# A change to a kernel

A Trainium2 kernel in raw Bass. Each change is traced through the code before it is run; then its result is given, and at the end why.

## The inputs

From the reference program:

~~~python
kernel_name = 'mk_adaln_attn_ffn_d1_seqx_r4_608ff7'
~~~

The reference program's inputs, by name, type and shape:

~~~text
x: float32 [64, 64, 512]
itok_B_0_7: int32 [64]
itok_B_0_6: int32 [64]
L0_cond_weights: float32 [8, 64, 64]
L0_attn_Wq: float32 [512, 2048]
L0_attn_Wk: float32 [512, 2048]
L0_attn_Wv: float32 [512, 2048]
L0_attn_Wb: float32 [512, 16]
L0_attn_bb: float32 [16]
L0_attn_Wg: float32 [512, 2048]
L0_attn_Wo: float32 [2048, 512]
L0_attn_qconv_w: float32 [2048, 4]
L0_attn_qconv_b: float32 [2048]
L0_attn_kconv_w: float32 [2048, 4]
L0_attn_kconv_b: float32 [2048]
L0_attn_qn_w: float32 [128]
L0_attn_qn_b: float32 [128]
L0_attn_kn_w: float32 [128]
L0_attn_kn_b: float32 [128]
L0_cond2_W: float32 [512, 512]
L0_cond2_A: float32 [8, 16, 512]
L0_cond2_Bm: float32 [8, 512, 16]
L0_cond2_scalings: float32 [8]
L0_ffn_weight: float32 [512, 512]
L0_ffn_bias: float32 [512]
~~~

## The kernel

This version passes the check below. Parts that the changes do not touch are left out, as marked.

~~~python
from contextlib import ExitStack
import concourse.bass as bass
from concourse import mybir
F32 = mybir.dt.float32
F32R = mybir.dt.float32r
BF16 = mybir.dt.bfloat16
I32 = mybir.dt.int32
ALU = mybir.AluOpType
ACT = mybir.ActivationFunctionType
AX = mybir.AxisListType
P = 128
LN_EPS = 1e-5
FFN_EPS = 1e-8
QB = 127.0
ROUND = 1.5 * 2.0**23
SPLIT_ORDER = [("o", 0), ("o", 1), ("o", 2), ("o", 3), ("q", 1), ("k", 1), ("g", 1), ("v", 0), ("v", 1),
# ... lines 17 to 23 stand in the diff
    H = Wb.shape[1]
    DK = Wq.shape[1] // H
    KC = D // P
    TOK = B * L
    GROUP = 1024
    HALF = 512
    GROUPS = TOK // GROUP
    TILES = GROUP // P
    HT = HALF // P
    ROWS = GROUP // L
    HROWS = HALF // L
    SET = 4
    SETS = H // SET
    UNITS = SET * 2
# ... lines 38 to 45 left out
               for n, w in (("q", Wq), ("k", Wk), ("g", Wg))}
    wv_parts = Wv.rearrange("(k p) (s c) -> s k p c", p=P, s=SETS)
# ... lines 48 to 53 stand in the diff
            return ctx.enter_context(nc.sbuf_tensor(name, shape, dt))
        def bank(name):
# ... lines 56 to 60 left out
        og_hi, og_lo = sb("og_hi", [P, SET, GROUP], F32R), sb("og_lo", [P, SET, GROUP], F32R)
        acc = sb("acc", [P, TILES, D])
        w_hi = {n: sb(f"w{n}_hi", [P, KC, P], F32R) for n in "qkg"}
        w_lo = {n: sb(f"w{n}_lo", [P, KC, P], F32R) for n in "qkg"}
# ... lines 65 to 72 stand in the diff
        ident_bf = sb("ident_bf", [P, P], BF16)
# ... lines 74 to 80 stand in the diff
        bb_col = sb("bb_col", [H, 1])
        ad_scale = sb("ad_scale", [P, B])
        subj_row = sb("subj_row", [1, B], I32)
        cond_pair = sb("cond_pair", [P, TILES, P])
        beta_tok = sb("beta_tok", [P, TILES, H])
# ... lines 86 to 127 stand in the diff
            return (g * SETS + s) * n + (k + begins_at.get(name, 0))
        def of_group(name, g, n, k):
            return g * n + (k + begins_at.get(name, 0))
# ... lines 131 to 150 left out
            eng.sem_inc(S["passed"], 1)
# ... lines 152 to 156 left out
        def _(sp):
# ... lines 158 to 167 left out
            for i, (cw, cb) in enumerate(((qconv_w, qconv_b), (kconv_w, kconv_b))):
                for s in range(SETS):
                    sp.dma_start(conv_tab[:, s, i, :, 0:4], cw.rearrange("(s j p) t -> s p j t", s=SETS, p=P)[s]
                                 ).then_inc(S["setup_in"], 16)
                    sp.dma_start(conv_tab[:, s, i, :, 4:5], cb.rearrange("(s j p o) -> s p j o", s=SETS, p=P, o=1)[s]
                                 ).then_inc(S["setup_in"], 16)
            for n, w, b in (("q", qn_w, qn_b), ("k", kn_w, kn_b)):
# ... lines 175 to 181 stand in the diff
            sp.dma_start(v[:, 3, 64:65], scalings.rearrange("(n o u) -> n o u", o=1, u=1).broadcast_to([NAD, RANK, 1])
                         ).then_inc(S["setup_in"], 16)
            sp.wait_ge(S["setup_ev"], 4)
            for t in range(KC):
                sp.dma_start(w2t_rows[t * P:(t + 1) * P, :], og_src[:, t, :]).then_inc(S["w2t_out"], 16)
            sp.wait_ge(S["setup_act"], 4)
# ... lines 188 to 198 stand in the diff
                sp.dma_start(raw_slot(name, c), set_src(name, j, 0)).then_inc(S[f"raw_in{c % RAW_SLOTS}"], 16)
            with sp.Fori(0, GROUPS) as g:
                sp.wait_ge(S["pv"], of_set("pv", g, 0, UNITS, 0))
# ... lines 202 to 211 left out
                for u in range(2):
                    sp.wait_ge(S["keep_done"], of_group("keep_done", g, 4, 2 * u + 2))
                    sp.dma_start(keep_rows[:, bass.ds(g * GROUP + u * HALF, HALF)], r["qk"[u]][0:H, :]
                                 ).then_inc(S["keep_out"], 16)
                with sp.Fori(0, SETS) as s:
                    nxt = (s + 1) % SETS
# ... lines 218 to 231 stand in the diff
                                     ).then_inc(S[f"raw_in{(NFIRST + c) % RAW_SLOTS}"], 16)
                for c in range(KC):
# ... lines 234 to 239 stand in the diff
            for i in range(2):
                sp.wait_ge(S[f"out_done{i}"], 16 * GROUPS * TILES // 2)
        @block.gpsimd
        def _(pool):
# ... lines 244 to 270 left out
            with pool.Fori(0, GROUPS) as g:
                with pool.Fori(0, SETS) as s:
# ... lines 273 to 278 left out
                    def split_next(first, last):
                        for c in range(first, last):
# ... lines 281 to 286 left out
                            else:
                                used = 2 * j if j else UNITS
# ... lines 289 to 294 stand in the diff
                            nc.gpsimd.tensor_scalar(r[x_][:], r[x_][:], ln[x_][:, 2:3], ln[x_][:, 1:2],
                                                    ALU.mult, ALU.add).then_inc(S[f"aff_{x_}"], 1)
# ... lines 297 to 315 stand in the diff
                    split("o", c, block_no(g, SETS, c + 1), NFIRST + c, slot_loads(g, SETS, c))
                for i in range(TILES):
                    pool.wait_ge(S["scaled"], of_group("scaled", g, TILES, i + 1))
                    t = gt[i % 2]
                    nc.gpsimd.tensor_tensor(t[:], t[:], bias_b[:], ALU.add).then_inc(S["out_ready"], 1)
                    pool.wait_ge(S["out_ready"], of_group("out_ready", g, TILES, i + 1))
                    nc.gpsimd.tensor_tensor(t[:], t[:], acc[:, i, :], ALU.add).then_inc(S["bias_added"], 1)
        @block.vector
        def _(dve):
            raise_own(dve, "dve")
            count = [0]
            def step(ins):
                count[0] += 1
                ins.then_inc(S["setup_dve"], 1)
                dve.wait_ge(S["setup_dve"], count[0])
# ... lines 331 to 352 left out
            for t in range(KC):
                f = acc[:, KC + t, :]
                step(V.tensor_scalar(f, f, st[:, 6, t:t + 1], ROUND, ALU.mult, ALU.add))
            for t in range(KC):
# ... lines 357 to 371 stand in the diff
            dve.wait_ge(S["setup_pe"], 10)
            for t in range(KC):
                V.tensor_copy(tern[:, :, t * P:(t + 1) * P],
                              h_banks[t][:].bitcast(BF16)[:, 0:D].rearrange("p (k c) -> p k c", k=KC)
# ... lines 376 to 378 left out
            with dve.Fori(0, GROUPS) as g:
# ... lines 380 to 383 left out
                for u in range(2):
                    dve.wait_ge(S["beta_done"], of_group("beta_done", g, 2, u + 1))
                    row = r["qk"[u]][0:H, :]
                    V.tensor_scalar(row, y["qk"[u]][0:H, :], -1.0, 1.0, ALU.mult, ALU.add).then_inc(S["keep_done"], 1)
                    dve.wait_ge(S["keep_done"], of_group("keep_done", g, 4, 2 * u + 1))
                    V.memset(rows8(row)[:, :, 0:1], 0.0).then_inc(S["keep_done"], 1)
                dve.wait_ge(S["beta_t"], of_group("beta_t", g, 1, 1))
                V.tensor_copy(beta_tok[:].rearrange("p i h -> p (i h)"), m0[:, 0:TILES * H]).then_inc(S["beta_tok_done"], 1)
                with dve.Fori(0, SETS) as s:
# ... lines 393 to 407 stand in the diff
                        yy, pp = rows8(y[x_][:]), rows8(pj[x_][:])
                        for k in range(1, 4):
# ... lines 410 to 418 left out
                    def evacuate_v(i):
                        dve.wait_ge(S["v_mm"], of_set("v_mm", g, s, TILES, i + 1))
                        if i == 0:
                            dve.wait_ge(S["pv"], of_set("pv", g, s, UNITS, 0))
                            dve.wait_ge(S["beta_tok_done"], of_group("beta_tok_done", g, 1, 1))
                        bt = beta_tok[:, i, bass.ds(s * SET, SET)].rearrange("p (h o) -> p h o", o=1).broadcast_to([P, SET, P])
                        V.tensor_tensor(v[:, i, :].rearrange("p (h c) -> p h c", h=SET),
                                        gen[i % 2][:].rearrange("p (h c) -> p h c", h=SET), bt, ALU.mult
                                        ).then_inc(S["v_ev"], 1)
                    def weigh(n):
                        dve.wait_ge(S["scores"], of_set("scores", g, s, UNITS, n + 1))
# ... lines 430 to 436 stand in the diff
                        dve.wait_ge(S["gated"], of_set("gated", g, s, UNITS, n + 1))
                        V.tensor_tensor(t[:], m1[:], t[:], ALU.mult).then_inc(S["og_done"], 1)
                        dve.wait_ge(S["og_done"], of_set("og_done", g, s, UNITS, n + 1))
                        V.tensor_copy(hi, t[:]).then_inc(S["oghi_done"], 1)
                        dve.wait_ge(S["oghi_done"], of_set("oghi_done", g, s, UNITS, n + 1))
                        V.tensor_tensor(lo, t[:], hi.bitcast(F32), ALU.subtract).then_inc(S["oglo_done"], 1)
                    def scan(n):
                        dve.wait_ge(S[f"keep_in{n % 2}"], of_set(f"keep_in{n % 2}", g, s, UNITS // 2 * 16, 16 * (n // 2 + 1)))
                        dve.wait_ge(S["pv"], of_set("pv", g, s, UNITS, n))
                        V.tensor_tensor_scan(decay[:], keep[:, n % 2, :], ident4[:].rearrange("p a b -> p (a b)"),
                                             0.0, ALU.mult, ALU.add).then_inc(S["scanned"], 1)
                    def accumulate(i):
                        dve.wait_ge(S["o_mm"], of_set("o_mm", g, s, TILES, i + 1))
                        if i == 0:
                            dve.wait_ge(S["acc_in"], of_group("acc_in", g, 16 * TILES, 16 * TILES))
# ... lines 452 to 459 stand in the diff
                        silu_lo("k", n)
# ... lines 461 to 473 stand in the diff
                    for i in range(HT, TILES):
                        accumulate(i)
# ... lines 476 to 491 left out
                def quantize(u):
# ... lines 493 to 515 left out
                    for i in range(HT):
                        no = HT * u + i
                        a = r["q"] if i % 2 else r["k"]
                        V.tensor_scalar(a[:], h_banks[i][:], st[:, 7, i:i + 1], QB, ALU.mult, ALU.min).then_inc(S["qa"], 1)
                        dve.wait_ge(S["qa"], of_group("qa", g, TILES, no + 1))
                        V.tensor_scalar(a[:], a[:], -QB, ROUND, ALU.max, ALU.add).then_inc(S["qb"], 1)
# ... lines 522 to 537 stand in the diff
                quantize(0)
                scale_out(0)
# ... lines 540 to 543 left out
        def _(act):
            raise_own(act, "act")
            A = nc.scalar
# ... lines 547 to 550 left out
            with act.Fori(0, GROUPS) as g:
# ... lines 552 to 555 left out
                for u in range(2):
                    act.wait_ge(S["z_mm"], of_group("z_mm", g, 2, u + 1))
                    A.activation(y["qk"[u]][0:H, :], h_banks[2 + u][0:H, :], ACT.Sigmoid, bias=bb_col[:]
                                 ).then_inc(S["beta_done"], 1)
                with act.Fori(0, SETS) as s:
# ... lines 561 to 577 stand in the diff
                                     bias=conv[:, i, j, 4:5]).then_inc(S[f"tap0_{x_}"], 1)
                    def silus(x_, n):
                        act.wait_ge(S[f"tap_{x_}"], of_set(f"tap_{x_}", g, s, UNITS * 3, 3 * n + 3))
                        A.activation(s_hi[x_][:], y[x_][:], ACT.Silu).then_inc(S[f"shi_{x_}"], 1)
                        act.wait_ge(S[f"shi_{x_}"], of_set(f"shi_{x_}", g, s, UNITS, n + 1))
# ... lines 583 to 604 stand in the diff
                    for i in range(HT * u, HT * u + HT):
                        act.wait_ge(S["x2_t"], of_group("x2_t", g, TILES, i + 1))
                        A.activation(og_hi[:, :, i * P:(i + 1) * P], gen[i % 2][:].rearrange("p (k c) -> p k c", k=KC),
                                     ACT.Identity).then_inc(S["x2_hi"], 1)
                def row_stats(u):
# ... lines 610 to 618 left out
                    A.activation(st[:, 3, :], st[:, 2, :], ACT.Abs_reciprocal_sqrt).then_inc(S["seed"], 1)
                def turned(u):
                    for i in range(HT):
                        no = HT * u + i
# ... lines 623 to 630 stand in the diff
                turned(0)
                row_stats(1)
                turned(1)
        @block.tensor
        def _(pe):
            raise_own(pe, "pe")
            T = nc.tensor
            def three(psum, pairs, start=True, stop=True):
                last = None
                for n, (lh, ll, rh, rl) in enumerate(pairs):
                    for m, (a, b) in enumerate(((lh, rh), (lh, rl), (ll, rh))):
                        last = T.matmul(psum, a, b, start=start and n == 0 and m == 0,
                                        stop=stop and n == len(pairs) - 1 and m == 2)
                return last
            pe.wait_ge(S["setup_in"], 16 * SETUP_LOADS)
            pe.wait_ge(S["setup_dve"], 7)
            for k in range(KC):
# ... lines 648 to 651 left out
                for t in range(KC):
                    mm = T.transpose(gen[k % 2][:, t * P:(t + 1) * P], acc[:, t, k * P:(k + 1) * P], ident[:])
                mm.then_inc(S["setup_pe"], 1)
            for k in range(KC):
                mm = T.transpose(m0[:, k * P:(k + 1) * P], v[:, 0, k * P:(k + 1) * P], ident[:])
            mm.then_inc(S["setup_pe"], 1)
            for k in range(KC):
                mm = T.transpose(m1[:, k * P:(k + 1) * P], v[:, 1, k * P:(k + 1) * P], ident[:])
# ... lines 660 to 666 stand in the diff
                mm.then_inc(S["setup_pe"], 1)
            pe.wait_ge(S["setup_ev"], 8)
            pe.wait_ge(S["setup_dve"], SETUP_DVE)
            with pe.Fori(0, GROUPS) as g:
                pe.wait_ge(S["cond_in"], of_group("cond_in", g, 16 * ROWS, 16 * ROWS))
                pe.wait_ge(S["xqt_ev"], of_group("xqt_ev", g, TILES, 0))
                for i in range(TILES):
# ... lines 674 to 676 left out
                    for k in range(KC):
                        mm = T.matmul(gen[i % 2][:, k * P:(k + 1) * P], v[:, i, k * P:(k + 1) * P],
                                      cond_pair[:, i, :], start=True, stop=True)
                    mm.then_inc(S["ht_mm"], 1)
                for u in range(2):
                    pe.wait_ge(S["ht_lo_done"], of_group("ht_lo_done", g, TILES, HT * (u + 1)))
                    pe.wait_ge(S["quant"], of_group("quant", g, TILES, 0))
                    cols = slice(u * HALF, (u + 1) * HALF)
                    three(h_banks[2 + u][:], [(wb_hi[:, k, :], wb_lo[:, k, :], ht_hi[:, k, cols], ht_lo[:, k, cols])
                                              for k in range(KC)]).then_inc(S["z_mm"], 1)
                for u in range(2):
# ... lines 688 to 691 left out
                    for i in range(HT):
                        no = HT * u + i
                        mm = T.transpose(m0[:, no * H:(no + 1) * H], y["qk"[u]][0:H, i * P:(i + 1) * P],
                                         ident[0:H, 0:H])
                mm.then_inc(S["beta_t"], 1)
                with pe.Fori(0, SETS) as s:
                    def variance(n):
# ... lines 699 to 709 stand in the diff
                            c = SPLIT_ORDER.index((x_, j)) + 1 if j else {"q": -2, "k": -1, "g": 0}[x_]
                            pe.wait_ge(S["w_split"], block_no(g, s, c))
                        if x_ == "q":
                            pe.wait_ge(S["gated"], of_set("gated", g, s, UNITS, n))
                        elif x_ == "k":
                            pe.wait_ge(S["tap_k"], of_set("tap_k", g, s, UNITS * 3, 3 * n))
                        else:
                            pe.wait_ge(S["tap_q"], of_set("tap_q", g, s, UNITS * 3, 3 * n + 3))
                        three(pj[x_][:], [(w_hi[x_][:, k, :], w_lo[x_][:, k, :], ht_hi[:, k, cols], ht_lo[:, k, cols])
                                          for k in range(KC)]).then_inc(S[f"proj_{x_}"], 1)
                    def values(i):
                        if i == 0:
                            pe.wait_ge(S["w_split"], block_no(g, s, -3))
                        if i < 2:
                            pe.wait_ge(S["acc_done"], of_set("acc_done", g, s, TILES, 0))
                        else:
                            pe.wait_ge(S["v_ev"], of_set("v_ev", g, s, TILES, i - 1))
                        cols = slice(i * P, (i + 1) * P)
                        three(gen[i % 2][:], [(ht_hi[:, k, cols], ht_lo[:, k, cols], w_hi["v"][:, k, :], w_lo["v"][:, k, :])
# ... lines 729 to 735 stand in the diff
                        T.matmul(cen[x_][:], center[:], s_lo[x_][:], start=False, stop=True).then_inc(S[f"cen_{x_}"], 1)
# ... lines 737 to 748 stand in the diff
                            mm = T.matmul(m1[:, cols], v[:, HT * (n % 2) + i, (n // 2) * P:(n // 2 + 1) * P],
                                          decay[:, cols], start=True, stop=True)
                        mm.then_inc(S["pv"], 1)
                    def project_out(i):
                        if i == 0:
                            pe.wait_ge(S["w_split"], block_no(g, s, 4))
                        if i % HT == 0:
                            pe.wait_ge(S["oglo_done"], of_set("oglo_done", g, s, UNITS, UNITS - 1 + i // HT))
                        if i < 2:
                            pe.wait_ge(S["v_ev"], of_set("v_ev", g, s, TILES, TILES))
                        else:
                            pe.wait_ge(S["acc_done"], of_set("acc_done", g, s, TILES, i - 1))
                        cols = slice(i * P, (i + 1) * P)
# ... lines 762 to 784 stand in the diff
                    for i in range(HT, TILES):
                        project_out(i)
                def turn_x2(u):
                    for i in range(HT * u, HT * u + HT):
# ... lines 789 to 792 left out
                        for k in range(KC):
                            mm = T.transpose(gen[i % 2][:, k * P:(k + 1) * P], acc[:, i, k * P:(k + 1) * P], ident[:])
                        mm.then_inc(S["x2_t"], 1)
# ... lines 796 to 802 stand in the diff
                def dense(u):
                    if u == 0:
                        pe.wait_ge(S["w_split"], block_no(g, SETS, KC))
                        pe.wait_ge(S["gated"], of_set("gated", g, SETS, UNITS, 0))
                    for i in range(HT):
# ... lines 808 to 810 left out
                        cols = slice(u * HALF + i * P, u * HALF + (i + 1) * P)
# ... lines 812 to 814 left out
                    for i in range(HT):
                        cols = slice(i * P, (i + 1) * P)
                        three(h_banks[i][:], [(s_hi["q"][:, cols], s_lo["q"][:, cols], b_hi[:], b_lo[:])],
                              start=False).then_inc(S["h_mm"], 1)
                def ffn(u):
                    def turn(i):
                        no = HT * u + i
                        pe.wait_ge(S["quant"], of_group("quant", g, TILES, no + 1))
                        pe.wait_ge(S["x2_lo"], of_group("x2_lo", g, TILES, TILES))
                        if no >= 2:
# ... lines 825 to 831 stand in the diff
                        pe.wait_ge(S["xqt_ev"], of_group("xqt_ev", g, TILES, no + 1))
# ... lines 833 to 839 stand in the diff
                    for i in range(HT):
# ... lines 841 to 873 left out
~~~

## The check

Each version is built for the chip and then run in the instruction-level simulator with its race detector on. The run must end, and the outputs must be finite and agree with the reference within bounds. A version can fail by a data race, a semaphore race, a deadlock, NaN or inf, wrong values, a read of memory that it has not written, or a refusal by the build. The simulator fills memory that was never written with NaN and refuses most reads of bytes that still belong to an earlier tile. The race detector takes semaphore waits and drains, with what follows from them, as order. Queue order serves between TensorE's matmuls and transposes, except in the row-tile case below; on another engine it does not order a compute instruction's write after an earlier compute instruction's read, whatever the distance. It also counts as data races, when nothing orders them, two engines on one PSUM bank and 32-partition quadrant, reads included; two matmuls from different row tiles of one tiling mode into one bank and quadrant; and two Pool instructions in which different Q7 cores both read or both write the same 16 partitions, the cores being counted from each operand's start partition. A wait on an engine's compute instruction covers its earlier compute instructions. Most reads of SBUF or PSUM bytes last written under another tensor's name are refused, padding included.

## Change 1, to the kernel above

~~~diff
--- before.py
+++ after.py
@@ -17,7 +17,7 @@
                ("q", 2), ("k", 2), ("g", 2), ("v", 2), ("v", 3), ("q", 3), ("k", 3), ("g", 3),
                ("q", 0), ("k", 0), ("g", 0)]
 FIRST_BLOCKS = [("v", 0), ("v", 1), ("v", 2), ("v", 3), ("q", 0), ("k", 0), ("g", 0)]
-RAW_SLOTS = 4
+RAW_SLOTS = 2
 def adaln_attn_ffn(nc, x, subjects, adapters, cond_w, Wq, Wk, Wv, Wb, bb, Wg, Wo, qconv_w, qconv_b,
                    kconv_w, kconv_b, qn_w, qn_b, kn_w, kn_b, W2, A2, B2, scalings, ffn_w, ffn_b, out):
     B, L, D = x.shape
@@ -48,6 +48,7 @@
     wo_rows = Wo.rearrange("(s j p) d -> s j p d", s=SETS, j=SET)
     keep_rows = nc.dram_tensor("keep_rows", [H, TOK], F32).ap()
     w2t_rows = nc.dram_tensor("w2t_rows", [D, D], F32).ap()
+    lora_parts = nc.dram_tensor("lora_parts", [4, P, D], F32).ap()
     gamma_row = nc.dram_tensor("gamma_row", [D], F32).ap()
     with ExitStack() as ctx:
         def sb(name, shape, dt=F32):
@@ -65,8 +66,6 @@
         w_hi["v"], w_lo["v"] = sb("wv_hi", [P, KC, D], F32R), sb("wv_lo", [P, KC, D], F32R)
         w_hi["o"], w_lo["o"] = sb("wo_hi", [P, SET, D], F32R), sb("wo_lo", [P, SET, D], F32R)
         raw = sb("raw", [P, RAW_SLOTS, D])
-        a_hi, a_lo = sb("a_hi", [P, KC, P], F32R), sb("a_lo", [P, KC, P], F32R)
-        b_hi, b_lo = sb("b_hi", [P, D], F32R), sb("b_lo", [P, D], F32R)
         wb_hi, wb_lo = sb("wb_hi", [P, KC, P], F32R), sb("wb_lo", [P, KC, P], F32R)
         tern = sb("tern", [P, KC, D], BF16)
         ident = sb("ident", [P, P])
@@ -74,7 +73,6 @@
         ident4 = sb("ident4", [P, HT, P])
         center = sb("center", [P, P], F32R)
         mean = sb("mean", [P, P], F32R)
-        gamma_b, bias_b = sb("gamma_b", [P, D]), sb("bias_b", [P, D])
         conv_tab = sb("conv_tab", [P, SETS, 2, SET, 5])
         conv = sb("conv", [P, 2, SET, 5])
         ln = {"q": sb("ln_q", [P, 3]), "k": sb("ln_k", [P, 3])}
@@ -86,42 +84,49 @@
         y = {n: sb(f"y_{n}", [P, HALF]) for n in "qk"}
         s_hi = {n: sb(f"s_hi_{n}", [P, HALF], F32R) for n in "qk"}
         s_lo = {n: sb(f"s_lo_{n}", [P, HALF], F32R) for n in "qk"}
+        c_ = {n: sb(f"c_{n}", [P, HALF]) for n in "qk"}
+        sq_hi = {n: sb(f"sq_hi_{n}", [P, HALF], F32R) for n in "qk"}
+        sq_lo = {n: sb(f"sq_lo_{n}", [P, HALF], F32R) for n in "qk"}
         r = {n: sb(f"r_{n}", [P, HALF]) for n in "qk"}
+        t_ = {n: sb(f"t_{n}", [P, HALF]) for n in "qk"}
         keep = sb("keep", [P, 2, HALF])
         decay = sb("decay", [P, HALF])
-        gt = [sb("gt0", [P, HALF]), sb("gt1", [P, HALF])]
-        xq = sb("xq", [P, 2, D], BF16)
-        xqt = sb("xqt", [P, 2, KC, P], BF16)
+        gt = [sb(f"gt{i}", [P, HALF]) for i in range(3)]
+        gamma_b, bias_b = c_["q"], c_["k"]
+        a_hi, a_lo = (t[:].rearrange("p (k c) -> p k c", k=KC) for t in (sq_hi["q"], sq_lo["q"]))
+        b_hi, b_lo = sq_hi["k"], sq_lo["k"]
+        xq = [decay[:, :].bitcast(BF16)[:, i * D:(i + 1) * D] for i in range(2)]
+        xqt = [keep[:, i, :].bitcast(BF16)[:, 0:D] for i in range(2)]
         st = sb("st", [P, 12, HT])
         og_src = v[:, 4:8, :]
         eps_ln = sb("eps_ln", [P, 1])
-        SETUP_LOADS = 2 * KC + 1 + KC + 4 * SETS + 4 + 1 + 1 + 1 + 2
+        SETUP_LOADS = 2 * KC + 1 + KC + 4 * SETS + 4 + 1 + 1 + 2
         SETUP_DVE = 33
         pj = {"q": bank("pj_q"), "k": bank("pj_k")}
         pj["g"] = pj["q"]
         cen = {"q": bank("cen_q"), "k": bank("cen_k")}
+        var = cen
         m0, m1 = bank("m0"), bank("m1")
-        var = {"q": m0, "k": m1}
         gen = [bank("gen0"), bank("gen1")]
         h_banks = [pj["q"], pj["k"], cen["q"], cen["k"]]
-        names = """passed setup_in wb_in gamma_out gamma_in w2t_out setup_pool setup_dve setup_act setup_pe setup_ev
-            x_in cond_in acc_in keep_out raw_in0 raw_in1 raw_in2 raw_in3
+        names = """passed setup_in wb_in gamma_out lora_out lora_in rows_in w2t_out setup_pool setup_dve setup_act setup_pe setup_ev
+            x_in cond_in acc_in keep_out raw_in0 raw_in1
             keep_in0 keep_in1 out_done0 out_done1
             conv_ready w_hi_done w_split aff_q aff_k sqlo_q sqlo_k bias_added out_ready
             ht_mm ht_hi_done ht_lo_done z_mm beta_done keep_done beta_t beta_tok_done
             proj_q proj_k proj_g cen_q cen_k var_q var_k scores pv v_mm o_mm
-            tap0_q tap0_k shi_q shi_k silu_q silu_k sqhi_q sqhi_k sq_q sq_k rs_q rs_k r2_q r2_k gated
+            tap0_q tap0_k shi_q shi_k silu_q silu_k sqhi_q sqhi_k sq_q sq_k cc_q cc_k rs_q rs_k r2_q r2_k gated
             tap_q tap_k slo_q slo_k t2_q t2_k u_q u_k n_q n_k v_ev scanned weighed og_done oghi_done
             oglo_done acc_done
             x2_t x2_hi x2_lo xa_mm xam xam_hi xam_lo w2_mm h_mm ssq absmax small seed quant qa qb xq_t xqt_ev
             ffn_mm scaled""".split()
         S = {n: sem(n) for n in names}
         RAISED = {
-            "pe": ["ht_mm", "pv", "h_mm", "o_mm"],
+            "pe": ["ht_mm", "pv", "h_mm", "o_mm", "ffn_mm"],
             "dve": ["quant", "scaled", "tap_q", "tap_k", "acc_done", "scanned", "oglo_done", "weighed", "og_done",
-                    "u_q", "u_k", "n_q", "n_k"],
+                    "t2_q", "t2_k", "slo_q", "slo_k", "n_q"],
             "act": ["xqt_ev", "gated"],
-            "pool": ["bias_added"],
+            "pool": ["bias_added", "n_k", "sqlo_q", "sqlo_k"],
         }
         begins_at = {name: 1 for group in RAISED.values() for name in group}
         def of_set(name, g, s, n, k):
@@ -175,7 +180,6 @@
                 sp.dma_start(ln[n][:, 0:1], w.rearrange("(p o) -> p o", o=1)).then_inc(S["setup_in"], 16)
                 sp.dma_start(ln[n][:, 1:2], b.rearrange("(p o) -> p o", o=1)).then_inc(S["setup_in"], 16)
             sp.dma_start(bb_col[:], bb.rearrange("(p o) -> p o", o=1)).then_inc(S["setup_in"], 16)
-            sp.dma_start(bias_b[:], ffn_b.rearrange("(o d) -> o d", o=1).broadcast_to([P, D])).then_inc(S["setup_in"], 16)
             sp.dma_start(subj_row[:], subjects.rearrange("(o b) -> o b", o=1)).then_inc(S["setup_in"], 16)
             sp.dma_start(v[:, 3, 0:B].bitcast(I32), adapters.rearrange("(o b) -> o b", o=1).broadcast_to([P, B])
                          ).then_inc(S["setup_in"], 16)
@@ -188,11 +192,13 @@
             sp.wait_ge(S["setup_dve"], 15)
             sp.dma_start(gamma_row.rearrange("(t p) -> p t", p=P), st[:, 1, :]).then_inc(S["gamma_out"], 16)
             sp.wait_ge(S["gamma_out"], 16)
-            sp.dma_start(gamma_b[:], gamma_row.rearrange("(o d) -> o d", o=1).broadcast_to([P, D])).then_inc(S["gamma_in"], 16)
             sp.wait_ge(S["w2t_out"], 16 * KC)
             sp.wait_ge(S["setup_pe"], 10)
             sp.wait_ge(S["setup_dve"], SETUP_DVE)
             sp.wait_ge(S["setup_ev"], 8)
+            for i, t in enumerate((sq_hi["q"], sq_lo["q"], sq_hi["k"], sq_lo["k"])):
+                sp.dma_start(lora_parts[i], t[:].bitcast(F32)).then_inc(S["lora_out"], 16)
+            sp.wait_ge(S["lora_out"], 64)
             for c, (name, j) in enumerate(FIRST_BLOCKS):
                 if c >= RAW_SLOTS:
                     sp.wait_ge(S["w_split"], c - RAW_SLOTS + 1)
@@ -218,14 +224,15 @@
                     def load_keep(n):
                         sp.wait_ge(S["scanned"], of_set("scanned", g, s, UNITS, max(n - 1, 0)))
                         if n == 0:
+                            sp.wait_ge(S["ffn_mm"], of_group("ffn_mm", g, TILES, 0))
                             sp.wait_ge(S["keep_out"], of_group("keep_out", g, 32, 32))
                         row = keep_rows[bass.ds(s * SET + n // 2, 1), bass.ds(g * GROUP + (n % 2) * HALF, HALF)]
                         sp.dma_start(keep[:, n % 2, :], row.broadcast_to([P, HALF])).then_inc(S[f"keep_in{n % 2}"], 16)
                     load_keep(0)
                     load_keep(1)
                     for c, (name, j) in enumerate(SPLIT_ORDER):
-                        if c in (4, 7, 9, 12, 14, 16):
-                            load_keep({4: 2, 7: 3, 9: 4, 12: 5, 14: 6, 16: 7}[c])
+                        for n in {7: (2,), 9: (3,), 12: (4,), 14: (5,), 17: (6, 7)}.get(c, ()):
+                            load_keep(n)
                         ahead = name == "v" or j == 0 and name in "qkg"
                         sp.wait_ge(S["w_split"], block_no(g, s, c - RAW_SLOTS + 1))
                         sp.dma_start(raw_slot(name, NFIRST + c), set_src(name, j, nxt if ahead else s)
@@ -234,6 +241,13 @@
                     sp.wait_ge(S["w_split"], block_no(g, SETS, c - RAW_SLOTS + 1))
                     sp.dma_start(raw_slot("o", NFIRST + c), w2t_rows[c * P:(c + 1) * P, :]
                                  ).then_inc(S[f"raw_in{(NFIRST + c) % RAW_SLOTS}"], 16)
+                for i, t in enumerate((sq_hi["q"], sq_lo["q"], sq_hi["k"], sq_lo["k"])):
+                    n = "qk"[i // 2]
+                    sp.wait_ge(S[f"var_{n}"], of_set(f"var_{n}", g, SETS, UNITS, 0))
+                    sp.dma_start(t[:].bitcast(F32), lora_parts[i]).then_inc(S["lora_in"], 16)
+                for n, (t, row) in {"q": (gamma_b, gamma_row), "k": (bias_b, ffn_b)}.items():
+                    sp.wait_ge(S[f"n_{n}"], of_set(f"n_{n}", g, SETS, UNITS, 0))
+                    sp.dma_start(t[:], row.rearrange("(o d) -> o d", o=1).broadcast_to([P, D])).then_inc(S["rows_in"], 16)
                 for i in range(TILES):
                     sp.wait_ge(S["bias_added"], of_group("bias_added", g, TILES, i + 1))
                     sp.dma_start(out_rows[g, i], gt[i % 2][:]).then_inc(S[f"out_done{i % 2}"], 16)
@@ -289,6 +303,8 @@
                                 pool.wait_ge(S[f"proj_{name}"], of_set(f"proj_{name}", g, s, UNITS, used))
                             split(name, j, block_no(g, s, c + 1), NFIRST + c, slot_loads(g, s, c))
                     def affine(n):
+                        pool.wait_ge(S["u_k"], of_set("u_k", g, s, UNITS, n + 1))
+                        nc.gpsimd.tensor_tensor(r["k"][:], c_["k"][:], r["k"][:], ALU.mult).then_inc(S["n_k"], 1)
                         for x_ in "qk":
                             pool.wait_ge(S[f"n_{x_}"], of_set(f"n_{x_}", g, s, UNITS, n + 1))
                             passed(pool)
@@ -297,19 +313,23 @@
                     def square_lo(x_, n):
                         pool.wait_ge(S[f"sqhi_{x_}"], of_set(f"sqhi_{x_}", g, s, UNITS, n + 1))
                         pool.wait_ge(S[f"sq_{x_}"], of_set(f"sq_{x_}", g, s, UNITS, n + 1))
-                        nc.gpsimd.tensor_tensor(s_lo[x_][:], y[x_][:], s_hi[x_][:].bitcast(F32), ALU.subtract
+                        nc.gpsimd.tensor_tensor(sq_lo[x_][:], y[x_][:], sq_hi[x_][:].bitcast(F32), ALU.subtract
                                                 ).then_inc(S[f"sqlo_{x_}"], 1)
                     early = {0: (0, 2), 1: (2, 6), 2: (7, 9), 3: (9, 11), 4: (12, 14), 5: (14, 16), 7: (17, 19)}
                     late = {1: (6, 7), 3: (11, 12), 5: (16, 17), 7: (19, 20)}
                     for n in range(UNITS):
                         if n:
-                            affine(n - 1)
+                            square_lo("q", n - 1)
+                            square_lo("k", n - 1)
+                        if n > 1:
+                            affine(n - 2)
                         if n in early:
                             split_next(*early[n])
-                        square_lo("q", n)
-                        square_lo("k", n)
                         if n in late:
                             split_next(*late[n])
+                    square_lo("q", UNITS - 1)
+                    square_lo("k", UNITS - 1)
+                    affine(UNITS - 2)
                     affine(UNITS - 1)
                 for c in range(KC):
                     pool.wait_ge(S["o_mm"], of_set("o_mm", g, SETS, TILES, 0))
@@ -357,15 +377,13 @@
                 f = acc[:, KC + t, :]
                 step(V.tensor_scalar(f, f, ROUND, 1.0, ALU.subtract, ALU.min))
             for t in range(KC):
-                step(V.tensor_scalar(xqt[:, t % 2, :, :].rearrange("p k c -> p (k c)") if t < 2 else xq[:, t % 2, :],
-                                     acc[:, KC + t, :], -1.0, None, ALU.max))
+                step(V.tensor_scalar(xqt[t] if t < 2 else xq[t % 2], acc[:, KC + t, :], -1.0, None, ALU.max))
             for t in range(KC):
                 dve.wait_ge(S["setup_pe"], t + 1)
                 V.tensor_copy(og_src[:, t, :], gen[t % 2][:]).then_inc(S["setup_ev"], 1)
             dve.wait_ge(S["setup_pe"], 5)
-            step(V.tensor_copy(a_hi[:].rearrange("p k c -> p (k c)"), m0[:]))
-            step(V.tensor_tensor(a_lo[:].rearrange("p k c -> p (k c)"), m0[:],
-                                 a_hi[:].rearrange("p k c -> p (k c)").bitcast(F32), ALU.subtract))
+            step(V.tensor_copy(sq_hi["q"][:], m0[:]))
+            step(V.tensor_tensor(sq_lo["q"][:], m0[:], sq_hi["q"][:].bitcast(F32), ALU.subtract))
             dve.wait_ge(S["setup_pe"], 6)
             step(V.tensor_copy(b_hi[:], m1[:]))
             step(V.tensor_tensor(b_lo[:], m1[:], b_hi[:].bitcast(F32), ALU.subtract))
@@ -393,15 +411,14 @@
                     def inverse_std(n):
                         for x_ in "qk":
                             dve.wait_ge(S[f"r2_{x_}"], of_set(f"r2_{x_}", g, s, UNITS, n + 1))
-                            V.scalar_tensor_tensor(out=y[x_][:], in0=var[x_][:], scalar=LN_EPS, in1=y[x_][:],
+                            V.scalar_tensor_tensor(out=t_[x_][:], in0=var[x_][:], scalar=LN_EPS, in1=t_[x_][:],
                                                    op0=ALU.add, op1=ALU.mult).then_inc(S[f"t2_{x_}"], 1)
                         for x_ in "qk":
                             dve.wait_ge(S[f"t2_{x_}"], of_set(f"t2_{x_}", g, s, UNITS, n + 1))
-                            V.scalar_tensor_tensor(out=r[x_][:], in0=y[x_][:], scalar=3.0, in1=r[x_][:],
+                            V.scalar_tensor_tensor(out=r[x_][:], in0=t_[x_][:], scalar=3.0, in1=r[x_][:],
                                                    op0=ALU.subtract, op1=ALU.mult).then_inc(S[f"u_{x_}"], 1)
-                        for x_ in "qk":
-                            dve.wait_ge(S[f"u_{x_}"], of_set(f"u_{x_}", g, s, UNITS, n + 1))
-                            V.tensor_tensor(r[x_][:], cen[x_][:], r[x_][:], ALU.mult).then_inc(S[f"n_{x_}"], 1)
+                        dve.wait_ge(S["u_q"], of_set("u_q", g, s, UNITS, n + 1))
+                        V.tensor_tensor(r["q"][:], c_["q"][:], r["q"][:], ALU.mult).then_inc(S["n_q"], 1)
                     def taps(x_, n):
                         j, i = n // 2, "qk".index(x_)
                         dve.wait_ge(S[f"tap0_{x_}"], of_set(f"tap0_{x_}", g, s, UNITS, n + 1))
@@ -430,7 +447,7 @@
                         dve.wait_ge(S["scanned"], of_set("scanned", g, s, UNITS, n + 1))
                         V.tensor_tensor(decay[:], m0[:], decay[:], ALU.mult).then_inc(S["weighed"], 1)
                     def gate_out(n):
-                        t = gt[n % 2]
+                        t = gt[n % 3]
                         hi = og_hi[:, n // 2, (n % 2) * HALF:(n % 2 + 1) * HALF]
                         lo = og_lo[:, n // 2, (n % 2) * HALF:(n % 2 + 1) * HALF]
                         dve.wait_ge(S["pv"], of_set("pv", g, s, UNITS, n + 1))
@@ -452,8 +469,8 @@
                         V.tensor_tensor(acc[:, i, :], acc[:, i, :], gen[i % 2][:], ALU.add).then_inc(S["acc_done"], 1)
                     dve.wait_ge(S["conv_ready"], of_set("conv_ready", g, s, 1, 1))
                     for n in range(UNITS):
-                        if n:
-                            inverse_std(n - 1)
+                        if n > 1:
+                            inverse_std(n - 2)
                         taps("q", n)
                         silu_lo("q", n)
                         taps("k", n)
@@ -461,13 +478,17 @@
                         if n < 2:
                             for i in range(HT):
                                 evacuate_v(HT * n + i)
+                        if n > 1:
+                            weigh(n - 2)
+                            gate_out(n - 2)
                         if n:
-                            weigh(n - 1)
-                            gate_out(n - 1)
-                        scan(n)
-                    accumulate(0)
+                            scan(n - 1)
+                    inverse_std(UNITS - 2)
+                    weigh(UNITS - 2)
+                    gate_out(UNITS - 2)
+                    scan(UNITS - 1)
                     inverse_std(UNITS - 1)
-                    for i in range(1, HT):
+                    for i in range(HT):
                         accumulate(i)
                     weigh(UNITS - 1)
                     gate_out(UNITS - 1)
@@ -522,16 +543,17 @@
                         dve.wait_ge(S["qb"], of_group("qb", g, TILES, no + 1))
                         if no >= 2:
                             dve.wait_ge(S["xq_t"], of_group("xq_t", g, TILES, no - 1))
-                        V.tensor_scalar(xq[:, i % 2, :], a[:], ROUND, None, ALU.subtract).then_inc(S["quant"], 1)
+                        V.tensor_scalar(xq[i % 2], a[:], ROUND, None, ALU.subtract).then_inc(S["quant"], 1)
                 def scale_out(u):
                     for i in range(HT):
                         no = HT * u + i
                         dve.wait_ge(S["ffn_mm"], of_group("ffn_mm", g, TILES, no + 1))
+                        if no == 0:
+                            dve.wait_ge(S["rows_in"], of_group("rows_in", g, 32, 32))
                         if no >= 2:
                             dve.wait_ge(S[f"out_done{no % 2}"], of_group(f"out_done{no % 2}", g, 8 * TILES, 16 * (no // 2)))
                         V.scalar_tensor_tensor(out=gt[no % 2][:], in0=(m0, m1)[no % 2][:], scalar=st[:, 8 + u, i:i + 1],
                                                in1=gamma_b[:], op0=ALU.mult, op1=ALU.mult).then_inc(S["scaled"], 1)
-                dve.wait_ge(S["gamma_in"], 16)
                 x2_low(0)
                 adapt(0)
                 x2_low(1)
@@ -561,17 +583,19 @@
                     def seed(n):
                         for x_ in "qk":
                             act.wait_ge(S[f"var_{x_}"], of_set(f"var_{x_}", g, s, UNITS, n + 1))
+                            if n:
+                                act.wait_ge(S["scores"], of_set("scores", g, s, UNITS, n))
                             if n == 0:
                                 act.wait_ge(S["keep_out"], of_group("keep_out", g, 32, 32))
                             A.activation(r[x_][:], var[x_][:], ACT.Abs_reciprocal_sqrt, bias=eps_ln[:]
                                          ).then_inc(S[f"rs_{x_}"], 1)
                         for x_ in "qk":
                             act.wait_ge(S[f"rs_{x_}"], of_set(f"rs_{x_}", g, s, UNITS, n + 1))
-                            A.activation(y[x_][:], r[x_][:], ACT.Square).then_inc(S[f"r2_{x_}"], 1)
+                            A.activation(t_[x_][:], r[x_][:], ACT.Square).then_inc(S[f"r2_{x_}"], 1)
                     def first_tap(x_, n):
                         i, j = "qk".index(x_), n // 2
                         act.wait_ge(S[f"proj_{x_}"], of_set(f"proj_{x_}", g, s, UNITS, n + 1))
-                        act.wait_ge(S[f"u_{x_}"], of_set(f"u_{x_}", g, s, UNITS, n))
+                        act.wait_ge(S[f"sqlo_{x_}"], of_set(f"sqlo_{x_}", g, s, UNITS, n))
                         if n == 0:
                             act.wait_ge(S["keep_done"], of_group("keep_done", g, 4, 4))
                         A.activation(y[x_][:], pj[x_][:], ACT.Identity, scale=conv[:, i, j, 3:4],
@@ -583,22 +607,28 @@
                         A.activation(y[x_][:], y[x_][:], ACT.Silu).then_inc(S[f"silu_{x_}"], 1)
                     def squares(x_, n):
                         act.wait_ge(S[f"cen_{x_}"], of_set(f"cen_{x_}", g, s, UNITS, n + 1))
-                        A.activation(s_hi[x_][:], cen[x_][:], ACT.Square).then_inc(S[f"sqhi_{x_}"], 1)
+                        if n:
+                            act.wait_ge(S[f"var_{x_}"], of_set(f"var_{x_}", g, s, UNITS, n))
+                        A.activation(sq_hi[x_][:], cen[x_][:], ACT.Square).then_inc(S[f"sqhi_{x_}"], 1)
                         A.activation(y[x_][:], cen[x_][:], ACT.Square).then_inc(S[f"sq_{x_}"], 1)
+                        act.wait_ge(S[f"n_{x_}"], of_set(f"n_{x_}", g, s, UNITS, n))
+                        if n == 0:
+                            act.wait_ge(S["bias_added"], of_group("bias_added", g, TILES, 0))
+                        A.activation(c_[x_][:], cen[x_][:], ACT.Identity).then_inc(S[f"cc_{x_}"], 1)
                     def gate(n):
                         act.wait_ge(S["proj_g"], of_set("proj_g", g, s, UNITS, n + 1))
-                        act.wait_ge(S["oglo_done"], of_set("oglo_done", g, s, UNITS, max(n - 1, 0)))
-                        A.activation(gt[n % 2][:], pj["g"][:], ACT.Silu).then_inc(S["gated"], 1)
+                        act.wait_ge(S["oglo_done"], of_set("oglo_done", g, s, UNITS, max(n - 2, 0)))
+                        A.activation(gt[n % 3][:], pj["g"][:], ACT.Silu).then_inc(S["gated"], 1)
                     act.wait_ge(S["conv_ready"], of_set("conv_ready", g, s, 1, 1))
                     for n in range(UNITS):
-                        if n:
-                            seed(n - 1)
                         first_tap("q", n)
                         silus("q", n)
                         first_tap("k", n)
                         silus("k", n)
+                        gate(n)
+                        if n:
+                            seed(n - 1)
                         squares("q", n)
-                        gate(n)
                         squares("k", n)
                     seed(UNITS - 1)
                 def x2_high(u):
@@ -623,8 +653,7 @@
                         act.wait_ge(S["xq_t"], of_group("xq_t", g, TILES, no + 1))
                         if no >= 2:
                             act.wait_ge(S["ffn_mm"], of_group("ffn_mm", g, TILES, no - 1))
-                        A.activation(xqt[:, i % 2, :, :], gen[i % 2][:].bitcast(BF16)[:, 0:D]
-                                     .rearrange("p (k c) -> p k c", k=KC), ACT.Identity).then_inc(S["xqt_ev"], 1)
+                        A.activation(xqt[i % 2], gen[i % 2][:].bitcast(BF16)[:, 0:D], ACT.Identity).then_inc(S["xqt_ev"], 1)
                 x2_high(0)
                 x2_high(1)
                 row_stats(0)
@@ -660,7 +689,7 @@
             mm.then_inc(S["setup_pe"], 1)
             pe.wait_ge(S["setup_dve"], 29)
             for t in range(KC):
-                src = xqt[:, t % 2, :, :].rearrange("p k c -> p (k c)") if t < 2 else xq[:, t % 2, :]
+                src = xqt[t] if t < 2 else xq[t % 2]
                 for k in range(KC):
                     mm = T.transpose(h_banks[t][:].bitcast(BF16)[:, k * P:(k + 1) * P], src[:, k * P:(k + 1) * P],
                                      ident_bf[:])
@@ -699,11 +728,9 @@
                         for x_ in "qk":
                             pe.wait_ge(S[f"sqhi_{x_}"], of_set(f"sqhi_{x_}", g, s, UNITS, n + 1))
                             pe.wait_ge(S[f"sqlo_{x_}"], of_set(f"sqlo_{x_}", g, s, UNITS, n + 1))
-                            pe.wait_ge(S["weighed" if x_ == "q" else "og_done"], of_set("weighed" if x_ == "q" else "og_done", g, s, UNITS, n))
-                            if n == 0:
-                                pe.wait_ge(S["beta_tok_done"], of_group("beta_tok_done", g, 1, 1))
-                            T.matmul(var[x_][:], mean[:], s_hi[x_][:], start=True, stop=False)
-                            T.matmul(var[x_][:], mean[:], s_lo[x_][:], start=False, stop=True).then_inc(S[f"var_{x_}"], 1)
+                            pe.wait_ge(S[f"cc_{x_}"], of_set(f"cc_{x_}", g, s, UNITS, n + 1))
+                            T.matmul(var[x_][:], mean[:], sq_hi[x_][:], start=True, stop=False)
+                            T.matmul(var[x_][:], mean[:], sq_lo[x_][:], start=False, stop=True).then_inc(S[f"var_{x_}"], 1)
                     def project(x_, n):
                         j, cols = n // 2, slice((n % 2) * HALF, (n % 2 + 1) * HALF)
                         if n == 0 or n % 2 == 0:
@@ -729,7 +756,7 @@
                                               for k in range(KC)]).then_inc(S["v_mm"], 1)
                     def centre(x_, n):
                         pe.wait_ge(S[f"slo_{x_}"], of_set(f"slo_{x_}", g, s, UNITS, n + 1))
-                        pe.wait_ge(S[f"n_{x_}"], of_set(f"n_{x_}", g, s, UNITS, n))
+                        pe.wait_ge(S[f"t2_{x_}"], of_set(f"t2_{x_}", g, s, UNITS, n))
                         if n == 0:
                             pe.wait_ge(S["beta_done"], of_group("beta_done", g, 2, 2))
                         T.matmul(cen[x_][:], center[:], s_hi[x_][:], start=True, stop=False)
@@ -737,12 +764,16 @@
                     def score(n):
                         pe.wait_ge(S["aff_q"], of_set("aff_q", g, s, UNITS, n + 1))
                         pe.wait_ge(S["aff_k"], of_set("aff_k", g, s, UNITS, n + 1))
+                        pe.wait_ge(S["weighed"], of_set("weighed", g, s, UNITS, n))
+                        if n == 0:
+                            pe.wait_ge(S["beta_tok_done"], of_group("beta_tok_done", g, 1, 1))
                         for i in range(HT):
                             cols = slice(i * P, (i + 1) * P)
                             mm = T.matmul(m0[:, cols], r["k"][:, cols], r["q"][:, cols], start=True, stop=True)
                         mm.then_inc(S["scores"], 1)
                     def attend(n):
                         pe.wait_ge(S["weighed"], of_set("weighed", g, s, UNITS, n + 1))
+                        pe.wait_ge(S["og_done"], of_set("og_done", g, s, UNITS, n))
                         pe.wait_ge(S["v_ev"], of_set("v_ev", g, s, TILES, HT * (n % 2 + 1)))
                         for i in range(HT):
                             cols = slice(i * P, (i + 1) * P)
@@ -762,23 +793,24 @@
                         three(gen[i % 2][:], [(og_hi[:, j, cols], og_lo[:, j, cols], w_hi["o"][:, j, :], w_lo["o"][:, j, :])
                                               for j in range(SET)]).then_inc(S["o_mm"], 1)
                     for n in range(UNITS):
+                        project("q", n)
+                        project("k", n)
                         if n:
                             variance(n - 1)
-                        project("q", n)
-                        project("k", n)
                         if n < 2:
                             for i in range(HT):
                                 values(HT * n + i)
+                        project("g", n)
+                        if n > 1:
+                            score(n - 2)
                         centre("q", n)
-                        if n:
-                            score(n - 1)
-                        project("g", n)
                         centre("k", n)
-                        if n:
-                            attend(n - 1)
-                    project_out(0)
+                        if n > 1:
+                            attend(n - 2)
                     variance(UNITS - 1)
-                    for i in range(1, HT):
+                    score(UNITS - 2)
+                    attend(UNITS - 2)
+                    for i in range(HT):
                         project_out(i)
                     score(UNITS - 1)
                     attend(UNITS - 1)
@@ -796,7 +828,9 @@
                 def adapter_down(u):
                     cols = slice(u * HALF, (u + 1) * HALF)
                     pe.wait_ge(S["x2_lo"], of_group("x2_lo", g, TILES, HT * (u + 1)))
-                    if u:
+                    if u == 0:
+                        pe.wait_ge(S["lora_in"], of_group("lora_in", g, 64, 64))
+                    else:
                         pe.wait_ge(S["scaled"], of_group("scaled", g, TILES, HT * u))
                     three(m0[:], [(a_hi[:, k, :], a_lo[:, k, :], og_hi[:, k, cols], og_lo[:, k, cols])
                                   for k in range(KC)]).then_inc(S["xa_mm"], 1)
@@ -825,7 +859,7 @@
                             pe.wait_ge(S["xqt_ev"], of_group("xqt_ev", g, TILES, no - 1))
                         for k in range(KC):
                             mm = T.transpose(gen[i % 2][:].bitcast(BF16)[:, k * P:(k + 1) * P],
-                                             xq[:, i % 2, k * P:(k + 1) * P], ident_bf[:])
+                                             xq[i % 2][:, k * P:(k + 1) * P], ident_bf[:])
                         mm.then_inc(S["xq_t"], 1)
                     def product(i):
                         no = HT * u + i
@@ -833,7 +867,7 @@
                         if no >= 2:
                             pe.wait_ge(S["scaled"], of_group("scaled", g, TILES, no - 1))
                         for k in range(KC):
-                            mm = T.matmul((m0, m1)[no % 2][:], xqt[:, i % 2, k, :], tern[:, k, :],
+                            mm = T.matmul((m0, m1)[no % 2][:], xqt[i % 2][:, k * P:(k + 1) * P], tern[:, k, :],
                                           start=(k == 0), stop=(k == KC - 1))
                         mm.then_inc(S["ffn_mm"], 1)
                     turn(0)
~~~

### Trace

1. The diff, hunk by hunk.
- `RAW_SLOTS` goes from 4 to 2; `raw_in2` and `raw_in3` go.
- `lora_parts` is new DRAM. `a_*` and `b_*` become aliases of `sq_hi`/`sq_lo`, and `gamma_b`/`bias_b` aliases of `c_`. `xq` lies in `decay`, `xqt` in `keep`. `gt` has 3 buffers.
- `var` moves from `m0`/`m1` to the `cen` banks. New semaphores are `lora_*`, `rows_in` and `cc_*`; `RAISED` changes.
- SP: it saves the lora parts at setup, reloads them per group, loads the gamma and bias rows, and moves the `load_keep` positions.
- Pool: it takes `n_k`; `square_lo` writes `sq_lo`; `affine` runs two units late.
- DVE: `inverse_std`, `weigh` and `gate_out` run two units late, `scan` one late.
- Act: `seed` writes `t_`, `squares` writes `sq_hi` and `c_`, and `gate` comes before `seed`.
- PE: `variance`, `score`, `centre`, `attend` and `project_out` are reordered with new waits.

2. Raw slots. In the set loop, c=0 loads block 7 into slot 7 % 2 = 1, last held by block 5. The wait is `block_no(g, s, c - RAW_SLOTS + 1)`, with argument -1, meaning six blocks split, so block 5 is done. The 20 blocks of `SPLIT_ORDER` keep the parity from set to set. This is consistent.

3. Aliases at setup. Does the lora save read `sq_hi` and `sq_lo` before Act reuses them? SP waits `lora_out` >= 64 before it issues the first raw loads, and the projections depend on those loads. Hence `squares` in group 0 comes after. The values are written by DVE, and SP waits `SETUP_DVE`.

4. Lora and row reloads. The DMA into `sq_hi["q"]` waits `var_q` for the whole group, and that covers the last mean matmul. `adapter_down(0)` waits `lora_in` at 64 per group. Four transfers of 16 make 64, and the two rows make 32, matching `rows_in`. The next group's `squares` at n=0 waits `cen_x`, which PE completes after its earlier reads of those bytes. Before `c_` is rewritten, Act waits `bias_added` of the former group. Closed.

5. Views. `decay` holds 512 fp32, or 1024 bf16: two `xq` of 512. `keep[:, i, :]` gives 1024 bf16, of which 512 serve as `xqt[i]`. `load_keep(0)` waits `ffn_mm` of the earlier group, so PE has finished reading `xqt`. `ffn_mm` is raised by PE, so its zero-count wait in group 0 is met.

6. The shared `cen` bank. `variance(n)` overwrites `cen` after `cc_x` n+1, which Act signals when the last of its three reads is done. `centre(n)` overwrites the variance of unit n-1, so it waits `t2_x` with count n, i.e. `t2` of unit n-1. DVE signals that in `inverse_std(n-1)`. That protection is right for data, but where does `inverse_std(n-1)` now stand in the DVE stream? The loop has `if n > 1: inverse_std(n - 2)`, so `inverse_std(n-1)` is the opening of DVE trip n+1.

7. Trip 0 (g=0, s=0). PE: `project` q and k, values 0 to 3, g, then `centre` with t2 count 0, met by the raise to 1. DVE: taps, silu lows, `evacuate_v`, with no inverse, weigh or scan. Act ends with `squares`, and its `n_x` waits have count 0. All proceed.

8. Trip 1. PE: q, k, `variance(0)`, values 4 to 7, g, `centre("q", 1)`, which waits for t2 of unit 0.
- Act does the taps and silus, `gate(1)`, then `seed(0)` (needs `var` of unit 0), which gives `r2`.
- DVE ends trip 1 with `scan(0)`, waiting only for `keep_in0` and `pv` count 0. It enters trip 2 and runs `inverse_std(0)`, signalling t2 of unit 0.
- PE passes `centre(1)`. Since n=1 there is no `attend`. Pool's `square_lo("q", 0)` precedes all of this and only needs unit 0 squares. Trip 1 completes.

9. Trip 2, the first with two-late work. PE order is q, k, `variance(1)`, g, `score(0)`, `centre("q", 2)`, `centre("k", 2)`, `attend(0)`.
- `score(0)` needs `aff` of unit 0. Pool at n=2 runs `square_lo` of unit 1 and then `affine(0)`, fed by `inverse_std(0)`. It proceeds.
- `centre("q", 2)` waits `of_set("t2_q", g, s, UNITS, 2)`, i.e. value 3 with the raise: t2 of units 0 and 1.
- DVE trip 2 order: `inverse_std(0)`, taps and silu lows of unit 2, `weigh(0)`, `gate_out(0)`, `scan(1)`. Then trip 3 begins with `inverse_std(1)`, the only source of the third value.

10. Can DVE reach trip 3 without PE passing `centre(2)`? `weigh(0)` needs `scores` 1, given by `score(0)` ahead of the centre. `gate_out(0)` then executes `dve.wait_ge(S["pv"], of_set("pv", g, s, UNITS, n + 1))`, with n=0: one real `pv` above the raised start, so value 2. The increment of `pv` in the set loop is `mm.then_inc(S["pv"], 1)` at the end of `attend`. `attend(0)` sits behind both centres of trip 2 in PE's stream.

11. Does the raise help? `pv` starts at 1 through PE's raise and `t2_q` at 1 through DVE's, while `begins_at` adds 1 to both thresholds. PE waits for 3 on `t2_q` while it stands at 2; DVE waits for 2 on `pv` while it stands at 1. Neither stream can pass its own wait, so PE and DVE block each other. Timing does not enter.

12. Others at that point. Act in trip 2 can run `seed(1)`, since `var` of unit 1 and `scores` 1 exist, so `r2` of unit 1 is ready. It then stops in `squares("q", 2)` on `cen_q`. Act cannot signal `t2` or `pv`. Pool stops on later squares. No other printed instruction increments either semaphore.

13. Remaining places. `gate(n)` writes `gt[n % 3]` after `oglo_done` n-2, which covers unit n-3. `seed(n)` rewrites `r` after `scores` n, and at n=0 `var` of the new set covers the previous set's last score on PE. `silu_lo` and `quantize` are partly left out, but what shows gives no earlier race.

14. Weighing. Setup and trips 0 and 1 hold together. The circle at trip 2 of the first set (PE in `centre("q", 2)` for `t2` of unit 1, DVE in `gate_out(0)` for `pv` of unit 0) occurs on every schedule. The forecast is a hang.

Verdict before the run: it deadlocks (chance of passing: 2 in 100).

### Result

The version deadlocked.

~~~text
DeadlockException: Deadlock detected!
simulate(): machine quiescent with 9 timeline(s) still parked — deadlock:
  Core 0: PE waits for DVE, DVE waits for PE.
  The program has branches, so an instruction said to be still to come may never run.
  Core 0: PE is stuck at I-3258 (Matmult, kernel.py:762): t2_q (Sem172) is 2 and must be >= 3. DVE I-1683 (TensorScalarPtr, kernel.py:414) adds 1 on each pass of its loop, and DVE is stuck in that loop at I-1716; 7 more instructions would add to it.
  Core 0: DVE is stuck at I-1716 (EventSemaphore, just before kernel.py:455): pv (Sem148) is 1 and must be >= 2. PE I-3270 (Matmult, kernel.py:780) would add 1, but comes 9 instructions after I-3258, where PE is stuck; 7 more instructions would add to it.
  Core 0: ACT is stuck at I-2433 (EventSemaphore, just before kernel.py:612): cen_q (Sem143) is 2 and must be >= 3. PE I-3061 (Matmult, kernel.py:763) adds 1 on each pass of its loop, and PE is stuck in that loop at I-3258; 7 more instructions would add to it.
  Core 0: PL is stuck at I-1049 (EventSemaphore, just before kernel.py:316): sqhi_q (Sem157) is 2 and must be >= 3. ACT I-2341 (Activation, kernel.py:612) adds 1 on each pass of its loop, and ACT is stuck in that loop at I-2433; 7 more instructions would add to it.
  Core 0: SP is stuck at I-4220 (FusedRegOps, just before kernel.py:230): scanned (Sem179) is 2 and must be >= 3. DVE I-1681 (TensorScalarPtr, kernel.py:463) adds 1 on each pass of its loop, and DVE 
~~~

## Trying a fix

Steps 9 to 11 found this circle: PE's `t2_q` at 2 of 3, DVE's `pv` at 1 of 2. `attend` lagging two units behind both centres set it off. A repair must raise `pv` first; swapping the calls keeps every guard and recurs nowhere else printed.

~~~diff
--- before.py
+++ after.py
@@ -804,8 +804,7 @@
                         if n > 1:
                             score(n - 2)
+                            attend(n - 2)
                         centre("q", n)
                         centre("k", n)
-                        if n > 1:
-                            attend(n - 2)
                     variance(UNITS - 1)
                     score(UNITS - 2)
~~~

`attend(n - 2)` needs `weigh(n - 2)`, which DVE reaches without `centre` of unit n. Then `gate_out(n - 2)`, `scan(n - 1)` and `inverse_std(n - 1)` run and release the centres; after trip 7 the opening is `inverse_std(UNITS - 2)`. Act's `n_k` waits and the positions of `load_keep` also unwind. No count or space changes. The remaining risk is a fault in later sets or the FFN tail, where lines are left out. A pass is likely. Chance of passing: 80 in 100.

The patched version passed the check.

The pass confirms that the moved call breaks the circle and that the later trips and the FFN tail run through. The patch cures the fault and adds no order: `centre` already needed `inverse_std(n-1)`, which DVE reaches after `gate_out(n-2)` and hence after `attend(n-2)`. The rest of the change is kept. The try was too strict in saying that a repair must raise `pv` first: raising `t2` first, with `inverse_std(n-1)` placed between `weigh(n-2)` and `gate_out(n-2)` in DVE's stream, would open this circle too (not run). The lag of `attend` did set it off: before the change `attend` stood behind both centres of its trip too, but only one unit late, and the circle closed because `attend(n-2)` moved behind the centres of unit n. No other printed place needs mending; the patched version was not run on a chip.

## Why change 1 failed

The deciding rule is in the code: an in-order stream cannot pass a wait whose only increment depends on its own later instruction. In the earlier kernel `centre` waited `n_x` of unit n-1, signalled at the start of DVE trip n, ahead of that trip's `gate_out`. A chip would hang as well (not run); the Trainium skill's page on debugging hangs lists unsatisfiable semaphore waits as a cause.

The trace in hindsight. The forecast of a hang was right, and steps 9 to 11 decided it. Step 12 also matches: Act stands on `cen_q` and Pool on `sqhi_q`. Step 2 rested on `block_no`, whose body is left out, and step 13 passed over `silu_lo`, whose body is left out whole, and the partly unseen `quantize`. The failing run reaches only trip 2 of the first set. The patched version's pass covers the later trips and the group-level reloads of step 4, whose lines the patch leaves alone.

To carry over. When calls of a software pipeline move to other trips or a buffer is merged into another's bank, place each wait in its stream's trip and check that the stream that signals it can get there without anything the waiter issues later.
